# A change to a kernel

A Trainium2 kernel in raw Bass. Each change is traced through the code before it is run; then its result is given, and at the end why.

## The inputs

The reference program's inputs, by name, type and shape:

~~~text
x: float32 [64, 512, 512]
ctx_1024: float32 [64, 77, 512]
L0_xattn_Wq: float32 [512, 16, 32]
L0_xattn_Wk: float32 [512, 4, 32]
L0_xattn_Wv: float32 [512, 4, 32]
L0_xattn_Wo: float32 [32, 512]
L0_ffn_weight: float32 [512, 512]
L0_ffn_bias: float32 [512]
~~~

## The kernel

This version passes the check below. Parts that the changes do not touch are left out, as marked.

~~~python
from contextlib import ExitStack
import numpy as np
import concourse.bass as bass
from concourse import mybir
B, S, E = 64, 512, 512
CTX = 77
HEADS, GROUPS, D = 4, 4, 32
HD = HEADS * D
P = 128
EC = E // P
TPB = S // P
NP_ = B * TPB // 2
NT = B * TPB
SC = HEADS * CTX
VC = D + 2
CHUNKS = 3
CR = -(-SC // CHUNKS)
STARTS = [c * CR if (c + 1) * CR <= SC else SC - CR for c in range(CHUNKS)]
CROWS = B * CTX
CT = CROWS // P
CLAST = CROWS - CT * P
XS = 4
UN = 2 * XS
GRP = NP_ // UN
SLOTS = 16
KEPT = SLOTS
RING = SLOTS // XS
ZEROED = 5
BR = 9
CHEAD = 16
CTAIL = (CT - 6) // 4 * 4
PROJ, SCORE, VALUE, HEAD, RESID, STAT, RSTD = range(7)
EPS = 1e-5
MAGIC = float(12582912 + 0x6600)
HALF_OFFSET = 1536.0
ROPE_BASE = 10000.0
def segments():
    out = []
    for c, start in enumerate(STARTS):
        for h in range(HEADS):
            lo, hi = max(c * CR, CTX * h), min(start + CR, CTX * (h + 1))
            if lo < hi:
                out.append((c, lo - start, hi - lo, h, lo - CTX * h))
    return out
def build(nc, x, ctx_in, wq, wk, wv, wo, fw, fb, ident_d, qcos_d, qsin_d, kcos_d, ksin_d, out):
    F32, F32R = mybir.dt.float32, mybir.dt.float32r
    F16, BF16 = mybir.dt.float16, mybir.dt.bfloat16
    ALU, ACT, AX = mybir.AluOpType, mybir.ActivationFunctionType, mybir.AxisListType
    SEGS = segments()
    K_DMAS, V_DMAS = HEADS, len(SEGS)
# ... lines 51 to 54 left out
    with stack:
        def sb(name, shape, dt=F32):
            return stack.enter_context(nc.sbuf_tensor(name, shape, dt))
        def pb(name):
            return stack.enter_context(nc.psum_tensor(name, [P, 512], F32))
        def sem(name):
            return stack.enter_context(nc.semaphore(name))
        k_scr = nc.dram_tensor("k_scr", (P, 2, CROWS), F32, kind="Internal").ap()
        v_scr = nc.dram_tensor("v_scr", (CROWS, HEADS, VC), F32, kind="Internal").ap()
        x_sb = sb("x_sb", [P, XS, TPB, E])
        with nc.sbuf_tensor("wkv_parts", [P, 2, EC, 2 * HD], F32R) as wkv_r, \
                nc.sbuf_tensor("cT_parts", [P, 2, 2, EC, P], F32R) as cT_parts:
            pass
        PARTS = 2 * EC * 2 * HD + 2 * 2 * EC * P
        x1_sb = sb("x1_sb", [P, SLOTS * TPB * E])
        xT_sb = sb("xT_sb", [P, 2, EC, P])
# ... lines 71 to 97 left out
        rs2 = sb("rs2", [P, NT])
        cols = sb("cols", [P, 8])
        row_sb = sb("row_sb", [1, P + 2])
        ident = sb("ident", [P, P])
        ident16 = sb("ident16", [P, P], F16)
        ones_sb = sb("ones_sb", [P, P])
        qcos = sb("qcos", [P, TPB, D])
        qsin = sb("qsin", [P, TPB, D])
        wqs = sb("wqs", [P, EC, HD])
        wst = sb("wst", [P, E], F32R)
        wbar = sb("wbar", [P, D])
        wT = sb("wT", [P, EC, E], F16)
        bones = sb("bones", [BR, P], BF16)
        brow = sb("brow", [BR, E], BF16)
        rcol = sb("rcol", [BR, 8])
        a16 = sb("a16", [BR, 1], BF16)
        at = [PARTS]
        def early(*shape):
            n = int(np.prod(shape))
            v = x1_sb[:, at[0]:at[0] + n]
            at[0] += n
            names = "abcd"[:len(shape)]
            return v.rearrange(f"p ({' '.join(names)}) -> p {' '.join(names)}",
                               **{k: s for k, s in zip(names, shape)})
        wq_m = early(HD)
        wq_sb = early(EC, HEADS, GROUPS, D)
        wkv = early(EC, 2, HD)
        kcos = early(CT + 1, D)
# ... lines 126 to 128 left out
        ks_sb = early(2, HD)
        ka_sb = early(2, HD)
        kb_sb = early(2, HD)
        kr_sb = early(2, HD)
        kT_sb = early(2, 2, P)
        kT_r = kT_sb.bitcast(F32R)
        v_sb = early(4, HEADS, VC)
        vw_sb = early(2, HEADS, D)
        wo4 = early(E)
        woc = early(E)
        wo_m = early(1)
        wo_t = early(D)
        fbias = early(E)[0:BR, :]
        bpart16 = early(E // 2).bitcast(BF16)[0:BR, :]
        fw_sb = early(EC, E)
        fneg = early(EC, E)
        fpos = early(EC, E)
        w16 = early(EC, E // 2).bitcast(F16)
        assert at[0] <= SLOTS * TPB * E
        qm_sb = x_sb[:, 3, :, :].rearrange("p (a b) e -> p a b e", a=2)
        q16T_sb = x_sb[:, 0, :, :].bitcast(F16).rearrange("p a (t c r) -> p (a t) c r", t=2, c=EC)
        u_sb = x_sb[:, 1, :, :]
        st_a = x_sb[:, 2, 0, 0:NT]
        bank = [pb(f"bank{n}") for n in range(8)]
        ident_in, ktable_in, qtable_in = sem("ident_in"), sem("ktable_in"), sem("qtable_in")
        wq_in, wkv_in, wo_in, fw_in, fb_in = (sem(n) for n in ("wq_in", "wkv_in", "wo_in", "fw_in", "fb_in"))
        c_in = [sem(f"c_in{n}") for n in range(4)]
        k_out = [sem(f"k_out{n}") for n in range(2)]
        v_out = [sem(f"v_out{n}") for n in range(4)]
        x_in = [sem(f"x_in{n}") for n in range(XS)]
        k_in = [sem(f"k_in{n}") for n in range(2)]
        v_in = [sem(f"v_in{n}") for n in range(2)]
        x1_out = [sem(f"x1_out{n}") for n in range(XS)]
        x1_in = [sem(f"x1_in{n}") for n in range(XS)]
        y_out = [sem(f"y_out{n}") for n in range(XS)]
        zeroed = sem("zeroed")
# ... lines 165 to 174 left out
        xT_done_t, xT_copied_t, q_done, q_copied = (
            sem(n) for n in ("xT_done_t", "xT_copied_t", "q_done", "q_copied"))
        rope_mul, qr_ready, qT_done, qT_copied = (
            sem(n) for n in ("rope_mul", "qr_ready", "qT_done", "qT_copied"))
        sc_done_t, mx_ready, sub_done_t, exp_done_t = (
            sem(n) for n in ("sc_done_t", "mx_ready", "sub_done_t", "exp_done_t"))
        pT_done_t, pT_copied_t, pv_done, pv_copied = (
            sem(n) for n in ("pT_done_t", "pT_copied_t", "pv_done", "pv_copied"))
        rinv_ready, o_part, o_ready, ost_ready, wq_mean, wq_centred = (
            sem(n) for n in ("rinv_ready", "o_part", "o_ready", "ost_ready", "wq_mean", "wq_centred"))
        wq_summed = sem("wq_summed")
        oT_done, oT_copied, y_done_t, added_t, sq_done, amax_done = (
            sem(n) for n in ("oT_done", "oT_copied", "y_done_t", "added_t", "sq_done", "amax_done"))
        bn_step, mv_ready, mean_ready = sem("bn_step"), sem("mv_ready"), sem("mean_ready")
        mid, var_ready, rs2_ready, scale_T, scale_row, scale_B, scale_ready, bias_ready = (
            sem(n) for n in ("mid", "var_ready", "rs2_ready", "scale_T", "scale_row", "scale_B",
                             "scale_ready", "bias_ready"))
        quant_01, quant_23, qT2_done, qT2_copied, ffn_done_t, scaled_t, sum_done_t = (
            sem(n) for n in ("quant_01", "quant_23", "qT2_done", "qT2_copied", "ffn_done_t", "scaled_t", "sum_done_t"))
        def at_least(eng, s, n):
            if isinstance(n, int) and n <= 0:
                return
            eng.wait_ge(s, n)
        def steps(eng, step):
            for k in range(UN):
                step(k, k, 0)
            with eng.Fori(1, GRP) as g:
                for k in range(UN):
                    step(g * UN + k, k, g)
            for k in range(RSTD):
                step(NP_ + k, k, GRP)
        def stage(i, k, g, lag):
            if isinstance(i, int) and not 0 <= i - lag < NP_:
                return None
            return i - lag, (k - lag) % UN, g + (k - lag) // UN
        def x1_at(kj, gj, t=None):
            off = (gj % RING) * (UN * 2 * E) + kj * 2 * E
            if t is None:
                return x1_sb[:, bass.ds(off, 2 * E)]
            return x1_sb[:, bass.ds(off + t * E, E)]
        def x1_turn(g, k):
            return ((g + (B - KEPT) // XS) % RING) * (XS * TPB * E) + k * TPB * E
        def stat_of(a, j, t, back):
            return a[:, bass.ds((j - SLOTS if back else j + B - KEPT) * TPB + t, 1)]
        block = stack.enter_context(nc.Block())
        @block.sync
        def _(sp):
            sp.dma_start(ctx_sb[:, 0, :], ctx_rows[0:P, :]).then_inc(c_in[0], 16)
            sp.dma_start(ident[:, :], ident_d).then_inc(ident_in, 16)
            sp.dma_start(wkv[:, :, 0, :], wk.rearrange("(c p) n -> p c n", p=P)).then_inc(wkv_in, 16)
            sp.dma_start(wkv[:, :, 1, :], wv.rearrange("(c p) n -> p c n", p=P)).then_inc(wkv_in, 16)
# ... lines 226 to 232 left out
            def ctx_load(j, n, rows=P):
                sp.wait_ge(cT_done, j + 1)
                sp.dma_start(ctx_sb[0:rows, n, :], ctx_rows[bass.ds((j + 4) * P, rows), :]).then_inc(c_in[n], 16)
            def kv_store(j, n):
                sp.wait_ge(klo_ready, j - 1)
                sp.wait_ge(v_copied, j + 1)
                sp.wait_ge(v_ready, j + 1)
                sp.dma_start(v_scr[bass.ds(j * P, P), :, :], v_sb[:, n, :, :]).then_inc(v_out[n], 16)
                sp.dma_start(k_scr[:, :, bass.ds((j - 2) * P, P)], kT_sb[:, n % 2, :, :])\
                  .then_inc(k_out[n % 2], 16)
            sp.wait_ge(zeroed, ZEROED)
            for n in range(4):
                ctx_load(n, n)
                if n < 2:
                    sp.wait_ge(v_copied, n + 1)
                    sp.wait_ge(v_ready, n + 1)
                    sp.dma_start(v_scr[n * P:n * P + P, :, :], v_sb[:, n, :, :]).then_inc(v_out[n], 16)
                else:
                    kv_store(n, n)
                if n == 0:
                    sp.dma_start(wq_sb.rearrange("p c h g d -> p c (h g d)"),
                                 wq.rearrange("(c p) h g d -> p c (h g d)", p=P)).then_inc(wq_in, 16)
                elif n == 2:
                    sp.dma_start(fw_sb, fw.rearrange("(c p) k -> p c k", p=P)).then_inc(fw_in, 16)
                    sp.dma_start(qcos[:, :, :], qcos_d).then_inc(qtable_in, 16)
                    sp.dma_start(qsin[:, :, :], qsin_d).then_inc(qtable_in, 16)
                    sp.dma_start(fbias, fb.unsqueeze(0).broadcast_to([BR, E])).then_inc(fb_in, 16)
            sp.dma_start(x_sb[:, 0, :, :], xv[0]).then_inc(x_in[0], 16)
            groups = (CT - 4) // 4
            with sp.Fori(1, groups) as g:
                for n in range(4):
                    ctx_load(g * 4 + n, n)
                    kv_store(g * 4 + n, n)
            for j in range(groups * 4, CT + 3):
                if j + 4 <= CT:
                    ctx_load(j, j % 4, P if j + 4 < CT else CLAST)
                if j in (CT - 5, CT - 2):
                    b = 1 + (j == CT - 2)
                    sp.dma_start(x_sb[:, b, :, :], xv[b]).then_inc(x_in[b], 16)
# ... lines 272 to 285 left out
            for k in range(XS):
                sp.sem_inc(x1_out[k], 16 * RING)
            def batch_step(b, k, g, load=True, store=True):
                at_least(sp, added_t, 4 * (b - XS) + 4)
                if load:
                    sp.dma_start(x_sb[:, k, :, :].rearrange("p t e -> p (t e)"),
                                 xv[bass.ds(b, 1)].rearrange("b p t e -> p (b t e)")).then_inc(x_in[k], 16)
                if store:
                    store_x1(b - XS, k, g - 1)
            def store_x1(b, k, g):
                sp.dma_start(ov[bass.ds(b, 1)].rearrange("b p t e -> p (b t e)"),
                             x1_sb[:, bass.ds((g % RING) * (XS * TPB * E) + k * TPB * E, TPB * E)])\
                  .then_inc(x1_out[k], 16)
            def kv_step(b, k):
                at_least(sp, sc_done_t, 4 * (b - 2) + 4)
                for h in range(HEADS):
                    sp.dma_start(k_blk[D * h:D * h + D, k % 2, :, CTX * h:CTX * h + CTX],
                                 k_scr[D * h:D * h + D, :, bass.ds(b * CTX, CTX)]).then_inc(k_in[k % 2], 16)
                at_least(sp, pv_done, 2 * (b - 2) + 2)
                for c, r, n, h, a in SEGS:
                    sp.dma_start(v_blk[r:r + n, k % 2, c, h, :], v_scr[bass.ds(b * CTX + a, n), h, :])\
                      .then_inc(v_in[k % 2], 16)
            kv_step(0, 0)
            kv_step(1, 1)
            batch_step(3, 3, 0, store=False)
            kv_step(2, 2)
            kv_step(3, 3)
            with sp.Fori(1, (B - KEPT) // XS + 1) as g:
                for k in range(XS):
                    batch_step(g * XS + k, k, g)
                    kv_step(g * XS + k, k)
            for b in range(B - KEPT + XS, B):
                batch_step(b, b % XS, b // XS, store=False)
                kv_step(b, b % XS)
            def result_out(g, k, b):
                sp.wait_ge(sum_done_t, (g * XS + k) * TPB + TPB)
                sp.dma_start(ov[bass.ds(b, 1)].rearrange("b p t e -> p (b t e)"),
                             x1_sb[:, bass.ds(x1_turn(g, k), TPB * E)]).then_inc(y_out[k], 16)
            def x1_back(g, k):
                sp.wait_ge(y_out[k], (g - RING) * 16 + 16)
                sp.dma_start(x1_sb[:, bass.ds(x1_turn(g, k), TPB * E)],
                             ov[bass.ds(g * XS + k - SLOTS, 1)].rearrange("b p t e -> p (b t e)"))\
                  .then_inc(x1_in[k], 16)
            for k in range(XS):
                sp.wait_ge(x1_out[k], 16 * RING + 16 * ((B - KEPT) // XS))
            LAG = 2
            for j in range(SLOTS):
# ... lines 333 to 349 left out
        def _(pool):
            pool.memset(ones_sb[:, :], 1.0).then_inc(zeroed, 1)
            pool.memset(v_sb[:, :, :, D + 1:D + 2], 1.0).then_inc(zeroed, 1)
            pool.memset(k_blk[:, :, :, :], 0.0).then_inc(zeroed, 1)
# ... lines 354 to 356 left out
            def swapped(ap):
                return ap.rearrange("p (a b) -> p a b", b=2)[:, :, ::-1]
            def ctx_step(j, n, rows=P):
                pool.wait_ge(k_copied, j + 1)
                at_least(pool, kr_ready, j - 1)
                for table, dst in ((kcos, ka_sb), (ksin, kb_sb)):
                    row = table[0:rows, bass.ds(j, 1), :]
                    pool.tensor_tensor(dst[0:rows, n, :].rearrange("p (h d) -> p h d", h=HEADS),
                                       ks_sb[0:rows, n, :].rearrange("p (h d) -> p h d", h=HEADS),
                                       row.broadcast_to([rows, HEADS, D]), ALU.mult).then_inc(k_mul, 1)
                at_least(pool, kT_done, j - 1)
                pool.wait_ge(k_mul, 2 * j + 2)
                pool.tensor_tensor(kr_sb[0:rows, n, :].rearrange("p (a b) -> p a b", b=2),
                                   ka_sb[0:rows, n, :].rearrange("p (a b) -> p a b", b=2),
                                   swapped(kb_sb[0:rows, n, :]), ALU.add).then_inc(kr_ready, 1)
            pool.wait_ge(ktable_in, 32)
            ctx_step(0, 0)
# ... lines 374 to 380 left out
            def step(i, k, g):
                proj, score, value, head, resid, stat, rstd = (stage(i, k, g, lag) for lag in range(RSTD + 1))
                if rstd:
                    j, kj, gj = rstd
                    pool.wait_ge(var_ready, j + 1)
                    pool.tensor_tensor(rs2[:, bass.ds(2 * j, 2)], ve2_sb[:, kj % 2, :], mhalf[:, :], ALU.pow)\
                        .then_inc(rs2_ready, 1)
                if head:
                    j, kj, gj = head
                    pool.wait_ge(rinv_ready, j + 1)
                    pool.tensor_tensor(pw_sb[:, :, :, :].rearrange("p t h d -> p (t h) d"),
                                       pv_sb[:, :, :, 0:D + 1].rearrange("p t h d -> p (t h) d"),
                                       rinv_sb[:, :, :].rearrange("p t h -> p (t h)").unsqueeze(2)
                                       .broadcast_to([P, 2 * HEADS, D + 1]), ALU.mult).then_inc(o_part, 1)
                    pool.wait_ge(o_part, 2 * j + 1)
                    pool.tensor_tensor(pw2_sb[:, :, :, :], pw_sb[:, :, 0:2, :], pw_sb[:, :, 2:4, :],
                                       ALU.add).then_inc(o_part, 1)
                if score:
                    j, kj, gj = score
# ... lines 400 to 402 left out
                if head:
                    j, kj, gj = head
                    pool.wait_ge(o_part, 2 * j + 2)
                    pool.tensor_tensor(o_sb[:, :, :], pw2_sb[:, :, 0, :], pw2_sb[:, :, 1, :],
                                       ALU.add).then_inc(o_ready, 1)
                    at_least(pool, oT_done, j)
                    pool.tensor_tensor(ost_sb[:, :, :, 0, :],
                                       pw2_sb[:, :, 0, 0:D].unsqueeze(2).broadcast_to([P, 2, 2, D]),
                                       pw2_sb[:, :, 1, 0:D].unsqueeze(2).broadcast_to([P, 2, 2, D]),
                                       ALU.add).then_inc(o_ready, 1)
                    pool.wait_ge(o_ready, 2 * j + 2)
                    pool.tensor_tensor(ost_sb[:, :, :, 1, :],
                                       o_sb[:, :, 0:D].unsqueeze(2).broadcast_to([P, 2, 2, D]),
                                       ost_sb[:, :, :, 0, :].bitcast(F32), ALU.subtract).then_inc(ost_ready, 1)
                    pool.tensor_tensor(mean1[:, bass.ds(2 * j, 2)], o_sb[:, :, D], negm[:, kj, :],
                                       ALU.subtract).then_inc(mean_ready, 1)
                if proj:
                    j, kj, gj = proj
                    at_least(pool, qT_done, j)
                    pool.wait_ge(q_copied, j + 1)
                    half = slice(2 * (kj % 2), 2 * (kj % 2) + 2)
                    for table, dst in ((qcos, qa_sb), (qsin, qb_sb)):
                        pool.tensor_tensor(dst[:, :].rearrange("p (t h d) -> p t h d", t=2, h=HEADS),
                                           q_sb[:, :].rearrange("p (t h d) -> p t h d", t=2, h=HEADS),
                                           table[:, half, :].unsqueeze(2).broadcast_to([P, 2, HEADS, D]),
                                           ALU.mult).then_inc(rope_mul, 1)
                    pool.wait_ge(rope_mul, 2 * j + 2)
                    pool.tensor_tensor(qa_sb[:, :].rearrange("p (a b) -> p a b", b=2),
                                       qa_sb[:, :].rearrange("p (a b) -> p a b", b=2),
                                       swapped(qb_sb[:, :]), ALU.add).then_inc(qr_ready, 1)
            steps(pool, step)
        @block.scalar
        def _(act):
            act.wait_ge(wkv_in, 32)
            act.activation(wkv_r[:, 0, :, :], wkv.rearrange("p c a n -> p c (a n)"), ACT.Copy).then_inc(whi_ready, 1)
            def ctx_step(j, m, rows=P):
                act.wait_ge(cT_done, j + 1)
                at_least(act, kv_done, j - 1)
                act.activation(cT_r[m][:, 0, :, 0:rows],
                               bank[m][:, :].rearrange("p (c r) -> p c r", c=EC)[:, :, 0:rows],
                               ACT.Copy).then_inc(cT_copied, 1)
            def ctx_late(j, n, g, rows=P):
                m = n % 2
                act.wait_ge(kv_done, j + 1)
                at_least(act, k_mul, 2 * (j - 1))
                act.activation(ks_sb[0:rows, m, :], bank[2 + m][0:rows, 0:HD], ACT.Copy).then_inc(k_copied, 1)
                at_least(act, v_out[n], 16 * g)
                act.activation(v_sb[0:rows, n, :, 0:D],
                               bank[2 + m][0:rows, HD:2 * HD].rearrange("p (h d) -> p h d", h=HEADS),
                               ACT.Copy).then_inc(v_copied, 1)
            def keys_out(j, m, g, rows=P):
                act.wait_ge(kT_done, j + 1)
                at_least(act, k_out[m], 16 * g)
                act.activation(kT_r[:, m, 0, 0:rows], bank[4 + m][:, 0:rows], ACT.Copy).then_inc(kT_copied, 1)
# ... lines 457 to 541 left out
            def quantise(g, k, back):
                j = g * XS + k
                if back:
                    act.wait_ge(x1_in[k], (g - RING) * 16 + 16)
                at_least(act, qT2_done, 2 * j - 1)
                for t in range(2):
                    act.activation(qm_sb[:, 0, t, :], x1_sb[:, bass.ds(x1_turn(g, k) + t * E, E)], ACT.Copy,
                                   bias=MAGIC, scale=stat_of(rs2, j, t, back)).then_inc(quant_01, 1)
            def scale_out(g, k, back):
                j = g * XS + k
                for t in range(TPB):
                    act.wait_ge(ffn_done_t, 4 * j + t + 1)
                    at_least(act, sum_done_t, 4 * j + t - 3)
                    act.activation(u_sb[:, t, :], bank[4 + t][:, :], ACT.Identity,
                                   bias=stat_of(mean1, j, t, back), scale=cols[:, 6:7]).then_inc(scaled_t, 1)
# ... lines 557 to 569 left out
        def _(dve):
            done = [0]
            def then(ins):
                done[0] += 1
                ins.then_inc(prep, 1)
                dve.wait_ge(prep, done[0])
            dve.wait_ge(whi_ready, 1)
            dve.tensor_tensor(wkv_r[:, 1, :, :], wkv.rearrange("p c a n -> p c (a n)"), wkv_r[:, 0, :, :].bitcast(F32),
                              ALU.subtract).then_inc(wlo_ready, 1)
            def low_ctx(j, m, rows=P):
                dve.wait_ge(cT_copied, j + 1)
                dve.tensor_tensor(cT_r[m][:, 1, :, 0:rows],
                                  bank[m][:, :].rearrange("p (c r) -> p c r", c=EC)[:, :, 0:rows],
                                  cT_r[m][:, 0, :, 0:rows].bitcast(F32), ALU.subtract).then_inc(clo_ready, 1)
            low_ctx(0, 0)
            low_ctx(1, 1)
# ... lines 586 to 588 left out
            dve.wait_ge(ident_in, 16)
            dve.tensor_scalar(wo_t[0:D, 0:D], ident[0:D, 0:D], wo_m[0:D, 0:1], None, ALU.mult).then_inc(wo_ready, 1)
            then(dve.tensor_scalar(woc[:, :], wo4[:, :], 1.0 / HEADS, wo_m[:, 0:1], ALU.mult, ALU.subtract))
            then(dve.tensor_copy(wst[:, :], woc[:, :]))
# ... lines 593 to 596 left out
            def ctx_step(j, n, g, rows=P):
                dve.wait_ge(v_copied, j + 1)
                dve.tensor_tensor(vw_sb[0:rows, n % 2, :, :], v_sb[0:rows, n, :, 0:D],
                                  wbar[0:rows, :].unsqueeze(1).broadcast_to([rows, HEADS, D]),
                                  ALU.mult).then_inc(kv_read, 1)
                at_least(dve, v_out[n], 16 * g)
                dve.wait_ge(kv_read, j + 1)
                dve.tensor_reduce(v_sb[0:rows, n, :, D:D + 1].rearrange("p h a -> p (h a)"),
                                  vw_sb[0:rows, n % 2, :, :], AX.X, ALU.add).then_inc(v_ready, 1)
            def low_keys(j, n, rows=P):
                dve.wait_ge(kT_copied, j + 1)
                dve.tensor_tensor(kT_r[:, n, 1, 0:rows], bank[4 + n][:, 0:rows], kT_sb[:, n, 0, 0:rows],
                                  ALU.subtract).then_inc(klo_ready, 1)
            wq_groups = [wq_sb[:, :, :, g, :].rearrange("p c h d -> p (c h) d") for g in range(GROUPS)]
            wq_sum = wqs[:, :, :].rearrange("p c (h d) -> p (c h) d", h=HEADS)
            for j in range(CHEAD):
# ... lines 613 to 616 left out
                    low_keys(j - 2, j % 2)
                if j == 5:
                    dve.wait_ge(wq_in, 16)
                    then(dve.tensor_tensor(wq_sum, wq_groups[0], wq_groups[1], ALU.add))
                elif j == 6:
                    then(dve.tensor_tensor(wq_sum, wq_sum, wq_groups[2], ALU.add))
                elif j == 7:
                    dve.tensor_tensor(wq_sum, wq_sum, wq_groups[3], ALU.add).then_inc(wq_summed, 1)
                elif j == 8:
                    dve.wait_ge(fw_in, 16)
                    dve.tensor_reduce(cols[:, 0:1], fw_sb.rearrange("p c k -> p (c k)"), AX.X, ALU.add,
                                      apply_absolute_value=True).then_inc(fsum_ready, 1)
                elif j == 9:
                    then(dve.tensor_reduce(rcol[:, 0:3], ident[0:BR, 0:BR].rearrange("p (a b) -> p a b", a=3),
                                           AX.X, ALU.add))
                    then(dve.tensor_reduce(rcol[:, 3:6], ident[0:BR, 0:BR].rearrange("p (a b) -> p b a", a=3),
                                           AX.X, ALU.add))
                    dve.wait_ge(fb_in, 16)
                    then(dve.tensor_copy(bpart16, fbias))
                elif j == 10:
                    then(dve.tensor_scalar(brow[:, :], bpart16, rcol[:, 3:4], None, ALU.mult))
                    then(dve.tensor_tensor(fbias, fbias, bpart16, ALU.subtract))
                elif j == 11:
                    then(dve.tensor_copy(bpart16, fbias))
                    then(dve.scalar_tensor_tensor(out=brow[:, :], in0=bpart16, scalar=rcol[:, 4:5], in1=brow[:, :],
                                                  op0=ALU.mult, op1=ALU.add))
                elif j == 12:
                    then(dve.tensor_tensor(fbias, fbias, bpart16, ALU.subtract))
                    then(dve.scalar_tensor_tensor(out=brow[:, :], in0=fbias, scalar=rcol[:, 5:6], in1=brow[:, :],
                                                  op0=ALU.mult, op1=ALU.add))
                elif j == 13:
                    then(dve.tensor_copy(ident16[:, :], ident[:, :]))
            with dve.Fori(CHEAD // 4, CTAIL // 4) as g:
                for n in range(4):
                    low_ctx(g * 4 + n + 1, (n + 1) % 2)
                    ctx_step(g * 4 + n, n, g)
                    low_keys(g * 4 + n - 2, n % 2)
            for j in range(CTAIL, CT + 3):
                if j < CT:
                    low_ctx(j + 1, (j + 1) % 2, P if j + 1 < CT else CLAST)
                if j <= CT:
                    ctx_step(j, j % 4, j // 4, P if j < CT else CLAST)
# ... lines 659 to 661 left out
                if o == 0:
# ... lines 663 to 665 left out
                    dve.tensor_tensor(wqs[:, :, :], wqs[:, :, :], wq_m[:, :].unsqueeze(1).broadcast_to([P, EC, HD]),
                                      ALU.subtract).then_inc(wq_centred, 1)
                    then(dve.tensor_scalar(cols[:, 1:2], bank[6][:, HD:HD + 1], 1.0 / (E * E), None, ALU.mult))
                    dve.tensor_scalar(cols[:, 2:3], cols[:, 1:2], 0.5, None, ALU.mult).then_inc(prep, 1)
                    done[0] += 1
                    then(dve.tensor_scalar(cols[:, 3:4], cols[:, 1:2], -0.5, None, ALU.mult))
                if 1 <= o <= EC:
# ... lines 673 to 675 left out
                    then(dve.tensor_scalar(fneg[:, o - 1, :], fw_sb[:, o - 1, :], cols[:, 3:4], None, ALU.is_lt))
                    dve.tensor_tensor(w16[:, o - 1, :], fpos[:, o - 1, :], fneg[:, o - 1, :], ALU.subtract).then_inc(f_tern, 1)
            def step(i, k, g):
                proj, score, value, head, resid, stat, rstd = (stage(i, k, g, lag) for lag in range(RSTD + 1))
                if rstd:
                    j, kj, gj = rstd
                    if not resid:
                        dve.wait_ge(rs2_ready, j - 1)
                    dve.wait_ge(sq_done, 2 * j + 2)
                    dve.tensor_scalar(ve2_sb[:, kj % 2, :], ssq[:, bass.ds(2 * j, 2)], 1.0 / E, EPS, ALU.mult, ALU.add)\
                       .then_inc(var_ready, 1)
                if proj:
                    j, kj, gj = proj
                    dve.wait_ge(x_in[kj // 2], gj * 16 + 16)
                    dve.bn_stats(bn_sb[:, 0, :], x_sb[:, kj // 2, 2 * (kj % 2), :]).then_inc(bn_step, 1)
                if head:
                    j, kj, gj = head
                    dve.wait_ge(pv_copied, j + 1)
                    dve.reciprocal(rinv_sb[:, :, :], pv_sb[:, :, :, D + 1]).then_inc(rinv_ready, 1)
                if proj:
                    j, kj, gj = proj
# ... lines 697 to 710 left out
                if score:
# ... lines 712 to 716 left out
                    dve.tensor_tensor(qT_sb[:, 1, :], bank[3][:, 0:2 * P], qT_sb[:, 0, :].bitcast(F32),
                                      ALU.subtract).then_inc(qlo_ready, 1)
                if proj:
                    j, kj, gj = proj
# ... lines 721 to 725 left out
                if resid:
# ... lines 727 to 730 left out
                    for t in range(2):
                        dve.scalar_tensor_tensor(out=x1_at(kj, gj, t), in0=x_sb[:, kj // 2, 2 * (kj % 2) + t, :],
                                                 scalar=negm[:, kj, t:t + 1], in1=bank[t][:, :],
                                                 op0=ALU.add, op1=ALU.add).then_inc(added_t, 1)
                if score:
                    j, kj, gj = score
                    at_least(dve, pT_done_t, 2 * (j - 2) + 2)
                    dve.wait_ge(sc_done_t, 2 * j + 2)
                    for t in range(2):
                        dve.tensor_reduce(mx_sb[:, t, :], bank[4 + t][:, 0:SC].rearrange("p (h a) -> p h a", h=HEADS),
                                          AX.X, ALU.max).then_inc(mx_ready, 1)
                    for t in range(2):
                        dve.wait_ge(mx_ready, 2 * j + t + 1)
                        dve.tensor_tensor(e_sb[:, kj % 2, t, :].rearrange("p (h a) -> p h a", h=HEADS),
                                          bank[4 + t][:, 0:SC].rearrange("p (h a) -> p h a", h=HEADS),
                                          mx_sb[:, t, :].unsqueeze(2).broadcast_to([P, HEADS, CTX]),
                                          ALU.subtract).then_inc(sub_done_t, 1)
            steps(dve, step)
            done[0] = 0
            def mids(ins):
                done[0] += 1
                ins.then_inc(mid, 1)
                dve.wait_ge(mid, done[0])
            dve.wait_ge(amax_done, NP_)
            dve.wait_ge(rs2_ready, NP_)
            mids(dve.tensor_tensor(st_a, amax[:, :], rs2[:, :], ALU.mult))
            dve.tensor_reduce(cols[:, 2:3], st_a, AX.X, ALU.max).then_inc(scale_T, 1)
            dve.wait_ge(scale_row, 1)
            dve.tensor_reduce(row_sb[0:1, 0:1], bank[0][0:1, 0:P], AX.X, ALU.max).then_inc(scale_B, 1)
            dve.wait_ge(scale_row, 2)
            mids(dve.tensor_scalar(cols[:, 4:5], bank[1][:, 0:1], 1.0 / 127.0, None, ALU.mult))
            dve.tensor_tensor(cols[:, 6:7], cols[:, 1:2], cols[:, 4:5], ALU.mult).then_inc(mid, 1)
            done[0] += 1
            mids(dve.reciprocal(cols[:, 5:6], cols[:, 4:5]))
            dve.tensor_scalar(cols[:, 6:7], cols[:, 6:7], 1e-30, None, ALU.max).then_inc(mid, 1)
            done[0] += 1
            dve.tensor_scalar(rs2[:, :], rs2[:, :], cols[:, 5:6], None, ALU.mult).then_inc(scale_ready, 1)
            dve.wait_ge(mid, done[0])
            a, a1, a2, part, row = (cols[0:BR, 3:4], rcol[:, 6:7], rcol[:, 7:8], a16[:, :], rcol[:, 3:4])
            mids(dve.reciprocal(a, cols[0:BR, 6:7]))
            mids(dve.tensor_copy(part, a))
            mids(dve.tensor_tensor(a1, a, part, ALU.subtract))
            mids(dve.tensor_scalar(row, part, rcol[:, 0:1], None, ALU.mult))
            mids(dve.tensor_copy(part, a1))
            mids(dve.tensor_tensor(a2, a1, part, ALU.subtract))
            mids(dve.scalar_tensor_tensor(out=row, in0=part, scalar=rcol[:, 1:2], in1=row,
                                          op0=ALU.mult, op1=ALU.add))
            mids(dve.scalar_tensor_tensor(out=row, in0=a2, scalar=rcol[:, 2:3], in1=row,
                                          op0=ALU.mult, op1=ALU.add))
            dve.tensor_scalar(bones[:, :], ones_sb[0:BR, :], row, None, ALU.mult).then_inc(bias_ready, 1)
            def unoffset(j, m):
                dve.wait_ge(qT2_done, 2 * j + m + 1)
                at_least(dve, ffn_done_t, 4 * j + 2 * m - 2)
                dve.tensor_scalar(q16T_sb[:, 2 * m:2 * m + 2, :, :],
                                  bank[m][:, :].bitcast(F16).rearrange("p (t c r) -> p t c r", t=2, c=EC),
                                  -HALF_OFFSET, None, ALU.add).then_inc(qT2_copied, 1)
            def add(g, k, t):
                dve.wait_ge(scaled_t, (g * XS + k) * TPB + t + 1)
                x1_tile = x1_sb[:, bass.ds(x1_turn(g, k) + t * E, E)]
                dve.tensor_tensor(x1_tile, x1_tile, u_sb[:, t, :], ALU.add).then_inc(sum_done_t, 1)
            def quantise(g, k, back):
                j = g * XS + k
                if back:
                    dve.wait_ge(x1_in[k], (g - RING) * 16 + 16)
                at_least(dve, qT2_done, 2 * j)
                for t in range(2):
                    dve.tensor_scalar(qm_sb[:, 1, t, :], x1_sb[:, bass.ds(x1_turn(g, k) + (2 + t) * E, E)],
                                      stat_of(rs2, j, 2 + t, back), MAGIC, ALU.mult, ALU.add).then_inc(quant_23, 1)
            def turn(g, k, back):
                j = g * XS + k
                left = B - j if isinstance(j, int) else B
                for m in range(2):
                    if left > 1:
                        unoffset(j + 1, m)
                    if m == 1 and left > 2:
                        quantise(g + (k + 2) // XS, (k + 2) % XS, back)
                    for t in range(2):
                        add(g, k, 2 * m + t)
# ... lines 809 to 820 left out
        def _(pe):
            pe.wait_ge(ident_in, 16)
            def ctx_T(j, n, g, rows=P):
                pe.wait_ge(c_in[n], g * 16 + 16)
                at_least(pe, clo_ready, j - 1)
                for c in range(EC):
                    last = pe.transpose(bank[n % 2][:, c * P:c * P + rows],
                                        ctx_sb[0:rows, n, c * P:(c + 1) * P], ident[0:rows, 0:rows])
                last.then_inc(cT_done, 1)
            def ctx_kv(j, n, rows=P):
                m = n % 2
                at_least(pe, v_copied, j - 1)
                pe.wait_ge(clo_ready, j + 1)
                for n, (a, b) in enumerate(((0, 1), (1, 0), (0, 0))):
                    for c in range(EC):
                        last = pe.matmul(bank[2 + m][0:rows, 0:2 * HD], cT_r[m][:, a, c, 0:rows], wkv_r[:, b, c, :],
                                         start=n == 0 and c == 0, stop=n == 2 and c == EC - 1)
                last.then_inc(kv_done, 1)
            def ctx_kT(j, n, rows=P):
                m = n % 2
                pe.wait_ge(kr_ready, j + 1)
                at_least(pe, klo_ready, j - 1)
                pe.transpose(bank[4 + m][:, 0:rows], kr_sb[0:rows, m, :], ident[0:rows, 0:rows])\
                  .then_inc(kT_done, 1)
# ... lines 845 to 889 left out
            def step(i, k, g):
# ... lines 891 to 937 left out
                if value:
# ... lines 939 to 941 left out
                    for t in range(2):
                        for c, start in enumerate(STARTS):
                            last = pe.transpose(bank[6 + t][0:CR, c * P:(c + 1) * P],
                                                e_sb[:, kj % 2, t, start:start + CR], ident[:, :])
                        last.then_inc(pT_done_t, 1)
                if score:
                    j, kj, gj = score
# ... lines 949 to 953 left out
                    for t in range(2):
                        for n, (a, b) in enumerate(((0, 1), (1, 0), (0, 0))):
                            last = pe.matmul(bank[4 + t][:, 0:SC], qT_sb[:, a, t * P:(t + 1) * P],
                                             k_blk[:, slot, b, :].bitcast(F32R), start=n == 0, stop=n == 2)
                        last.then_inc(sc_done_t, 1)
                if value:
                    j, kj, gj = value
# ... lines 961 to 963 left out
                    for t in range(2):
                        pe.wait_ge(pT_copied_t, 2 * j + t + 1)
                        for c in range(CHUNKS):
                            last = pe.matmul(bank[6][:, t * HEADS * VC:(t + 1) * HEADS * VC],
                                             pT_sb[0:CR, t, c * P:(c + 1) * P],
                                             v_blk[0:CR, slot, c, :, :].rearrange("p h d -> p (h d)"),
                                             start=c == 0, stop=c == CHUNKS - 1)
                    last.then_inc(pv_done, 1)
            steps(pe, step)
            pe.wait_ge(scale_T, 1)
            pe.matmul(bank[0][0:1, 0:P], cols[:, 2:3], ident[:, :], start=True, stop=True).then_inc(scale_row, 1)
            pe.wait_ge(scale_B, 1)
            pe.matmul(bank[1][:, 0:1], ones_sb[0:1, :], row_sb[0:1, 0:1], start=True, stop=True)\
              .then_inc(scale_row, 1)
            def q_T(j, m):
                pe.wait_ge(quant_23 if m else quant_01, 2 * j + 2)
                at_least(pe, qT2_copied, 2 * j + m - 1)
                for t in range(2):
                    for c in range(EC):
                        q16 = qm_sb[:, m, t, c * P:(c + 1) * P].bitcast(F16)
                        at0 = (t * E + c * P) // 2
                        last = pe.transpose(bank[m][:, at0:at0 + P // 2].bitcast(F16), q16[:, ::2], ident16[:, :])
                last.then_inc(qT2_done, 1)
            def ffn(j, t):
                pe.wait_ge(qT2_copied, 2 * j + t // 2 + 1)
                at_least(pe, scaled_t, 4 * j + t - 3)
                pe.matmul(bank[4 + t][:, :], bones[:, :], brow[:, :], start=True, stop=False)
                for c in range(EC):
                    last = pe.matmul(bank[4 + t][:, :], q16T_sb[:, t, c, :], wT[:, c, :], start=False,
                                     stop=c == EC - 1)
                last.then_inc(ffn_done_t, 1)
            q_T(0, 0)
            q_T(0, 1)
            pe.wait_ge(bias_ready, 1)
            def batch(j, more=True):
                for m in range(2):
                    for t in range(2):
                        ffn(j, 2 * m + t)
                    if more:
                        q_T(j + 1, m)
            batch(0)
            with pe.Fori(1, B - 1) as j:
                batch(j)
            batch(B - 1, False)
def kernel(**inputs):
    import concourse.bacc as bacc
# ... lines 1010 to 1013 left out
    def tables(pos):
        ang = pos.astype(f)[..., None] * inv
        c, s = np.cos(ang), np.sin(ang)
        return (np.ascontiguousarray(np.repeat(c, 2, axis=-1), f),
                np.ascontiguousarray(np.stack([s, -s], axis=-1).reshape(*pos.shape, D), f))
# ... lines 1019 to 1035 left out
    aps = [nc.dram_tensor(n, a.shape, mybir.dt.from_np(a.dtype), kind="ExternalInput").ap()
           for n, a in arrays.items()]
    out = nc.dram_tensor("out_y", (B, S, E), mybir.dt.float32, kind="ExternalOutput").ap()
# ... lines 1039 to 1042 left out
~~~

## The check

Each version is built for the chip and then run in the instruction-level simulator with its race detector on. The run must end, and the outputs must be finite and agree with the reference within bounds. A version can fail by a data race, a semaphore race, a deadlock, NaN or inf, wrong values, a read of memory that it has not written, or a refusal by the build. The simulator fills memory that was never written with NaN and refuses most reads of bytes that still belong to an earlier tile.

## Change 1, to the kernel above

~~~diff
--- before.py
+++ after.py
@@ -26,7 +26,6 @@
 KEPT = SLOTS
 RING = SLOTS // XS
 ZEROED = 5
-BR = 9
 CHEAD = 16
 CTAIL = (CT - 6) // 4 * 4
 PROJ, SCORE, VALUE, HEAD, RESID, STAT, RSTD = range(7)
@@ -107,10 +106,6 @@
         wst = sb("wst", [P, E], F32R)
         wbar = sb("wbar", [P, D])
         wT = sb("wT", [P, EC, E], F16)
-        bones = sb("bones", [BR, P], BF16)
-        brow = sb("brow", [BR, E], BF16)
-        rcol = sb("rcol", [BR, 8])
-        a16 = sb("a16", [BR, 1], BF16)
         at = [PARTS]
         def early(*shape):
             n = int(np.prod(shape))
@@ -138,8 +133,6 @@
         woc = early(E)
         wo_m = early(1)
         wo_t = early(D)
-        fbias = early(E)[0:BR, :]
-        bpart16 = early(E // 2).bitcast(BF16)[0:BR, :]
         fw_sb = early(EC, E)
         fneg = early(EC, E)
         fpos = early(EC, E)
@@ -149,6 +142,7 @@
         q16T_sb = x_sb[:, 0, :, :].bitcast(F16).rearrange("p a (t c r) -> p (a t) c r", t=2, c=EC)
         u_sb = x_sb[:, 1, :, :]
         st_a = x_sb[:, 2, 0, 0:NT]
+        bias_sb = xT_sb[:, 0, :, :].rearrange("p c r -> p (c r)")
         bank = [pb(f"bank{n}") for n in range(8)]
         ident_in, ktable_in, qtable_in = sem("ident_in"), sem("ktable_in"), sem("qtable_in")
         wq_in, wkv_in, wo_in, fw_in, fb_in = (sem(n) for n in ("wq_in", "wkv_in", "wo_in", "fw_in", "fb_in"))
@@ -186,11 +180,12 @@
         oT_done, oT_copied, y_done_t, added_t, sq_done, amax_done = (
             sem(n) for n in ("oT_done", "oT_copied", "y_done_t", "added_t", "sq_done", "amax_done"))
         bn_step, mv_ready, mean_ready = sem("bn_step"), sem("mv_ready"), sem("mean_ready")
-        mid, var_ready, rs2_ready, scale_T, scale_row, scale_B, scale_ready, bias_ready = (
+        mid, var_ready, rs2_ready, scale_T, scale_row, scale_B, scale_ready = (
             sem(n) for n in ("mid", "var_ready", "rs2_ready", "scale_T", "scale_row", "scale_B",
-                             "scale_ready", "bias_ready"))
-        quant_01, quant_23, qT2_done, qT2_copied, ffn_done_t, scaled_t, sum_done_t = (
-            sem(n) for n in ("quant_01", "quant_23", "qT2_done", "qT2_copied", "ffn_done_t", "scaled_t", "sum_done_t"))
+                             "scale_ready"))
+        quant_01, quant_23, qT2_done, qT2_copied, ffn_done_t, scaled_t, sum_done_t, biased = (
+            sem(n) for n in ("quant_01", "quant_23", "qT2_done", "qT2_copied", "ffn_done_t", "scaled_t", "sum_done_t",
+                             "biased"))
         def at_least(eng, s, n):
             if isinstance(n, int) and n <= 0:
                 return
@@ -256,7 +251,6 @@
                     sp.dma_start(fw_sb, fw.rearrange("(c p) k -> p c k", p=P)).then_inc(fw_in, 16)
                     sp.dma_start(qcos[:, :, :], qcos_d).then_inc(qtable_in, 16)
                     sp.dma_start(qsin[:, :, :], qsin_d).then_inc(qtable_in, 16)
-                    sp.dma_start(fbias, fb.unsqueeze(0).broadcast_to([BR, E])).then_inc(fb_in, 16)
             sp.dma_start(x_sb[:, 0, :, :], xv[0]).then_inc(x_in[0], 16)
             groups = (CT - 4) // 4
             with sp.Fori(1, groups) as g:
@@ -317,6 +311,8 @@
             for b in range(B - KEPT + XS, B):
                 batch_step(b, b % XS, b // XS, store=False)
                 kv_step(b, b % XS)
+            sp.wait_ge(q_done, NP_)
+            sp.dma_start(bias_sb, fb.unsqueeze(0).broadcast_to([P, E])).then_inc(fb_in, 16)
             def result_out(g, k, b):
                 sp.wait_ge(sum_done_t, (g * XS + k) * TPB + TPB)
                 sp.dma_start(ov[bass.ds(b, 1)].rearrange("b p t e -> p (b t e)"),
@@ -431,6 +427,19 @@
                                        qa_sb[:, :].rearrange("p (a b) -> p a b", b=2),
                                        swapped(qb_sb[:, :]), ALU.add).then_inc(qr_ready, 1)
             steps(pool, step)
+            pool.wait_ge(fb_in, 16)
+            def add_bias(g, k):
+                j = g * XS + k
+                for m, read in enumerate((quant_01, quant_23)):
+                    pool.wait_ge(read, 2 * j + 2)
+                    half = x1_sb[:, bass.ds(x1_turn(g, k) + 2 * m * E, 2 * E)].rearrange("p (t e) -> p t e", t=2)
+                    pool.tensor_tensor(half, half, bias_sb.unsqueeze(1).broadcast_to([P, 2, E]),
+                                       ALU.add).then_inc(biased, 1)
+            for k in range(XS):
+                add_bias(0, k)
+            with pool.Fori(1, B // XS) as g:
+                for k in range(XS):
+                    add_bias(g, k)
         @block.scalar
         def _(act):
             act.wait_ge(wkv_in, 32)
@@ -626,24 +635,6 @@
                     dve.wait_ge(fw_in, 16)
                     dve.tensor_reduce(cols[:, 0:1], fw_sb.rearrange("p c k -> p (c k)"), AX.X, ALU.add,
                                       apply_absolute_value=True).then_inc(fsum_ready, 1)
-                elif j == 9:
-                    then(dve.tensor_reduce(rcol[:, 0:3], ident[0:BR, 0:BR].rearrange("p (a b) -> p a b", a=3),
-                                           AX.X, ALU.add))
-                    then(dve.tensor_reduce(rcol[:, 3:6], ident[0:BR, 0:BR].rearrange("p (a b) -> p b a", a=3),
-                                           AX.X, ALU.add))
-                    dve.wait_ge(fb_in, 16)
-                    then(dve.tensor_copy(bpart16, fbias))
-                elif j == 10:
-                    then(dve.tensor_scalar(brow[:, :], bpart16, rcol[:, 3:4], None, ALU.mult))
-                    then(dve.tensor_tensor(fbias, fbias, bpart16, ALU.subtract))
-                elif j == 11:
-                    then(dve.tensor_copy(bpart16, fbias))
-                    then(dve.scalar_tensor_tensor(out=brow[:, :], in0=bpart16, scalar=rcol[:, 4:5], in1=brow[:, :],
-                                                  op0=ALU.mult, op1=ALU.add))
-                elif j == 12:
-                    then(dve.tensor_tensor(fbias, fbias, bpart16, ALU.subtract))
-                    then(dve.scalar_tensor_tensor(out=brow[:, :], in0=fbias, scalar=rcol[:, 5:6], in1=brow[:, :],
-                                                  op0=ALU.mult, op1=ALU.add))
                 elif j == 13:
                     then(dve.tensor_copy(ident16[:, :], ident[:, :]))
             with dve.Fori(CHEAD // 4, CTAIL // 4) as g:
@@ -766,18 +757,7 @@
             done[0] += 1
             dve.tensor_scalar(rs2[:, :], rs2[:, :], cols[:, 5:6], None, ALU.mult).then_inc(scale_ready, 1)
             dve.wait_ge(mid, done[0])
-            a, a1, a2, part, row = (cols[0:BR, 3:4], rcol[:, 6:7], rcol[:, 7:8], a16[:, :], rcol[:, 3:4])
-            mids(dve.reciprocal(a, cols[0:BR, 6:7]))
-            mids(dve.tensor_copy(part, a))
-            mids(dve.tensor_tensor(a1, a, part, ALU.subtract))
-            mids(dve.tensor_scalar(row, part, rcol[:, 0:1], None, ALU.mult))
-            mids(dve.tensor_copy(part, a1))
-            mids(dve.tensor_tensor(a2, a1, part, ALU.subtract))
-            mids(dve.scalar_tensor_tensor(out=row, in0=part, scalar=rcol[:, 1:2], in1=row,
-                                          op0=ALU.mult, op1=ALU.add))
-            mids(dve.scalar_tensor_tensor(out=row, in0=a2, scalar=rcol[:, 2:3], in1=row,
-                                          op0=ALU.mult, op1=ALU.add))
-            dve.tensor_scalar(bones[:, :], ones_sb[0:BR, :], row, None, ALU.mult).then_inc(bias_ready, 1)
+            dve.wait_ge(scale_ready, 1)
             def unoffset(j, m):
                 dve.wait_ge(qT2_done, 2 * j + m + 1)
                 at_least(dve, ffn_done_t, 4 * j + 2 * m - 2)
@@ -785,7 +765,9 @@
                                   bank[m][:, :].bitcast(F16).rearrange("p (t c r) -> p t c r", t=2, c=EC),
                                   -HALF_OFFSET, None, ALU.add).then_inc(qT2_copied, 1)
             def add(g, k, t):
-                dve.wait_ge(scaled_t, (g * XS + k) * TPB + t + 1)
+                j = g * XS + k
+                dve.wait_ge(biased, 2 * j + t // 2 + 1)
+                dve.wait_ge(scaled_t, j * TPB + t + 1)
                 x1_tile = x1_sb[:, bass.ds(x1_turn(g, k) + t * E, E)]
                 dve.tensor_tensor(x1_tile, x1_tile, u_sb[:, t, :], ALU.add).then_inc(sum_done_t, 1)
             def quantise(g, k, back):
@@ -987,14 +969,12 @@
             def ffn(j, t):
                 pe.wait_ge(qT2_copied, 2 * j + t // 2 + 1)
                 at_least(pe, scaled_t, 4 * j + t - 3)
-                pe.matmul(bank[4 + t][:, :], bones[:, :], brow[:, :], start=True, stop=False)
                 for c in range(EC):
-                    last = pe.matmul(bank[4 + t][:, :], q16T_sb[:, t, c, :], wT[:, c, :], start=False,
+                    last = pe.matmul(bank[4 + t][:, :], q16T_sb[:, t, c, :], wT[:, c, :], start=c == 0,
                                      stop=c == EC - 1)
                 last.then_inc(ffn_done_t, 1)
             q_T(0, 0)
             q_T(0, 1)
-            pe.wait_ge(bias_ready, 1)
             def batch(j, more=True):
                 for m in range(2):
                     for t in range(2):
~~~

### Trace

1. The diff, in order.
- `BR` goes, and with it `bones`, `brow`, `rcol`, `a16`.
- `fbias` and `bpart16` leave the `early` layout, so `fw_sb`, `fneg`, `fpos`, `w16` move down in `x1_sb`.
- New view `bias_sb` over `xT_sb[:, 0]`.
- Semaphore `bias_ready` goes, `biased` arrives.
- The `fb` load moves from the sync engine's n == 2 slot to after the batch loop, behind `q_done >= NP_`.
- Pool gains a loop `add_bias` after `steps`.
- DVE loses the j == 9..12 work and the `mids` chain for `bones`; gains `wait_ge(scale_ready, 1)`.
- DVE `add` gains a wait on `biased`.
- PE `ffn` loses the bias matmul; `start=c == 0`. PE loses the `bias_ready` wait.

2. Layout. `PARTS` = 2·4·256 + 2·2·4·128 = 4096 words. The removed pieces were 512 + 256 words, placed after `wo_t`. Everything before them, including `kT_sb`, `v_sb` and `wo4`, keeps its offset. Only the four weight buffers shift by 768 words. Could one now lie under an `x1_sb` slot written too soon? All `early` buffers already lie under slots that `x1_at` writes in RESID, after DVE's setup code has ended; `w16` is consumed by PE setup work before the RESID matmuls. Those PE lines are left out, but the order depends on program phase and not on offset. Space only shrinks.

3. The bias bytes. `xT_sb` is [P, 2, 4, 128] F32, so `[:, 0]` is 512 words and the "p c r -> p (c r)" merge is contiguous. `fb.unsqueeze(0).broadcast_to([P, E])` gives [128, 512], matching. A source may repeat in a DMA, and the destination names each element once.

4. Does the load land while `xT_sb` is still in use? The sync engine waits `q_done >= NP_`, 128. If `q_done` counted tiles, 128 would be reached halfway and the load would race. The incrementing line is left out. The printed naming separates `xT_done_t`, `sc_done_t`, `pT_done_t` (two per pair) from `pv_done`, `qT_done`, `q_copied` (one per pair: `pool.wait_ge(q_copied, j + 1)`). `q_done` has no suffix and sits beside `q_copied`, so one per pair and 128 for the last of 128 pairs. The projection matmuls of the last pair read both halves of `xT_sb`, after ACT has produced them. The last `q_done` thus follows every reader and writer. No printed later line writes `xT_sb`.

5. Can that sync wait deadlock? Before it, the sync engine has issued `batch_step(63)` and `kv_step(63)`. Projection of pair 127 needs only x loads and on-chip work already fed. Nothing issued afterwards (results, reloads) is needed by `steps`. It is reached.

6. `fb_in`: one DMA, 16. Pool waits 16; DVE's old wait is gone with its consumers. One increment source, one use.

7. Pool `add_bias`, first trip, j = 0: `x1_turn(0, 0)` = ((0+12) % 4)·8192 = 0. m = 0 waits `quant_01 >= 2`, ACT's two reads of tiles 0 and 1. m = 1 waits `quant_23 >= 2`, DVE's two reads of tiles 2 and 3. Offsets 0 and 1024, each 1024 words: exactly the tiles read. Middle, g = 5, k = 2, j = 22: waits 46, offset (17 % 4)·8192 + 2·2048 = 12288, the same slot as batch turn 22. Last, g = 15, k = 3, j = 63: waits 128; 64 quantise calls make 128 increments. `Fori(1, 16)` plus the printed g = 0 copy covers 64 turns, assuming the exclusive bound that `Fori(1, GRP)` followed by an epilogue at `GRP` shows.

8. Other readers of those bytes at that time. The squares and `amax` readers: `quant_01` comes after the `rs2` scaling, which follows `amax_done` and `rs2_ready` at `NP_`. `store_x1` covers batches 0 to 47; the kept 48..63 were written after the slot's store. For reloaded turns, both quantise functions wait `x1_in[k]` before reading, so Pool's wait on their increments also places it after the reload. The next reload waits `y_out`, which follows `result_out`, which waits `sum_done_t`, which follows DVE's add, which follows `biased`. Closed chain.

9. DVE `add`: t = 0, 1 wait 2j+1; t = 2, 3 wait 2j+2. For j = 0: 1, 1, 2, 2; for 63: 127, 127, 128, 128. Pool's increments arrive per half in the same order. The add then reads x1 plus bias. `result_out` sees the final tile.

10. Cycle check. DVE's `turn(j)` reaches `add(j, 0)` after `unoffset(j+1, 0)`. It needs `biased >= 2j+1`, which needs ACT's `quantise(j)` and all Pool work up to turn j-1, whose `quant_23` DVE issued at least one turn earlier. `add(j, 2)` needs DVE's own `quantise(j)`, issued in turn j-2 or, for the first two, before the loop (`left > 2` and `q_T(0, 1)` needing `quant_23 >= 2` show this). ACT's `quantise` waits `qT2_done >= 2j-1`, not on `biased`. PE never waits on `biased`. No cycle.

11. Pool legality. Operands are SBUF, F32, 128 partitions, shapes [128, 2, 512] with a zero-step broadcast. In place at equal addresses, each core on its own partitions. The Trainium skill's page "GPSIMD Engine Reference" warns of a Pool instruction reading what a different core wrote just before; here the two halves are disjoint and the partitions identical.

12. Removed waits. PE's `bias_ready` came after DVE's `steps` and scale chain. Now `ffn(0, 0)` waits `qT2_copied >= 1`, incremented by `unoffset(0, 0)` later on DVE. Banks 4 to 7 could have ACT readers too; `unoffset` needs `qT2_done`, which needs `quant_01` from ACT after its steps. Equal or stronger. The removed DVE chain also placed `rs2` scaling before DVE's quantise; the explicit `wait_ge(scale_ready, 1)` restores that. `cols[:, 6:7]` is covered by `dve.wait_ge(mid, done[0])` and, for ACT, arrives before `scaled_t` work through `ffn_done_t`.

13. PSUM flags. The first matmul now has `start=c == 0` and the last `stop`; c = 1..3 accumulate. The skill's PSUM page says the first matmul of a group must clear the written bits; it does, over a bank holding only this group.

14. `prep` loses nine increments together with their waits, since `then` uses the running `done`. A hard number on another engine in the left-out lines would break, but none is printed. `ident16` at j == 13 stays, as does `ones_sb` for the scale broadcast.

15. Value. Before: u = (acc + fb/s)·s + mean. Now: acc·s + mean, added to x1 + fb. Same sum. Quantisation reads x1 before the bias, since Pool waits for the reads. Rounding is no worse than the three-part bf16 bias.

16. Weighing. No fault was found on the printed lines. The riskiest access is the DMA into `xT_sb[:, 0]`, closed by `sp.wait_ge(q_done, NP_)` given one `q_done` per pair. Next is Pool's in-place write of x1, closed by `pool.wait_ge(read, 2 * j + 2)` and `dve.wait_ge(biased, ...)`. The forecast is that the version passes.

Verdict before the run: it passes the check (chance of passing: 88 in 100).

### Result

The version passed the check. It also gave the right result on a Trainium2 chip.

## Why change 1 passed

A near version failed with a data race:

~~~text
RaceCondition: Single-core race (core 0)
READ(rs2) without proper synchronization with prior op WRITE(rs2) which is DVE instruction #2242, but this READ is only synchronized with DVE instructions through #2241.
Prior Instruction I-4567 : DVE TensorScalarPtr out=[dt.float32@rs2_set:[[256, 128], [1, 256]]] in=[dt.float32@rs2_set:[[256, 128], [1, 256]], dt.float32@cols_set+5:[[8, 128], [1, 1]]] op0=AluOpType.mult reverse0=False op1=AluOpType.bypass reverse1=False apply_transpose=False is_tensor_scalar_addr=False is_scalar_tensor_tensor=False is_tensor_tensor_scan=False negate_second_output=False  update:S[scale_ready]++1
[cut]
~~~

From that version to this one:

~~~diff
--- before.py
+++ after.py
@@ -758,4 +758,5 @@
             dve.tensor_scalar(rs2[:, :], rs2[:, :], cols[:, 5:6], None, ALU.mult).then_inc(scale_ready, 1)
             dve.wait_ge(mid, done[0])
+            dve.wait_ge(scale_ready, 1)
             def unoffset(j, m):
                 dve.wait_ge(qT2_done, 2 * j + m + 1)
~~~

This change most easily breaks at the DVE read of `rs2` in `quantise`. `dve.tensor_scalar(rs2[:, :], ...)` increments `scale_ready`, not `mid`, so the following `dve.wait_ge(mid, done[0])` covers only instructions before it.

In the kernel before the change, the `bones` chain followed. Its eight `mids` calls incremented `mid` from instructions issued after the `rs2` write, and DVE waited on each. Waiting on a later DVE completion also covered the write. The change removes that chain, and `dve.wait_ge(scale_ready, 1)` takes over.

The near version lacks only that line. Its message names the write as DVE instruction #2242, with `update:S[scale_ready]++1`, and says the read is synchronized only through #2241. The reader is cut off, but is likely DVE's first `quantise`, which takes `stat_of(rs2, j, 2 + t, back)` as its scalar.

The rule is that a same-engine read after a write, with no explicit drain between them, needs a semaphore wait. The message enforces it, and the Trainium skill's page "VectorE: DVE Perf Modes" says that the DRAIN after every DVE op does not make a same-engine read-after-write safe, with stale scalar operands measured on trn2.

The new Pool write is closed separately: `pool.wait_ge(read, 2 * j + 2)` puts it after both quantising reads, and `dve.wait_ge(biased, 2 * j + t // 2 + 1)` puts the add after it.

The trace in hindsight. Step 12 decided it: it saw that the removed chain had ordered the `rs2` scaling before DVE's `quantise`, and that `wait_ge(scale_ready, 1)` restores this. Step 16 ranked the DMA into `xT_sb` as riskiest instead, but the near version's race was on `rs2`.

Steps 7 to 10 closed the in-place bias add, and their counts hold: 46 and 12288 for j = 22, and 128 for j = 63. Step 4 inferred from naming that `q_done` counts once per pair, as its increment is left out; the pass supports that ordering but does not print the count. Steps 2, 8 and 14 also leaned partly on left-out lines. The pass leaves no failure from them in this version.

To carry over. When a chain of instructions with waits is removed from the Vector engine, check which earlier write it ordered as a side effect, above all one that increments a different semaphore from the wait that remains before its reader.
